# A change to a kernel

A Trainium2 kernel in raw Bass. Each change is traced through the code before it is run; then its result is given, and at the end why.

## The inputs

The reference program's inputs, by name, type and shape:

~~~text
L0_attn_x: float32 [4, 512, 128]
L0_attn_W_dq: float32 [64, 128]
L0_attn_W_uq: float32 [128, 64]
L0_attn_W_dkv: float32 [64, 128]
L0_attn_W_uk: float32 [128, 64]
L0_attn_W_uv: float32 [128, 64]
L0_attn_W_o: float32 [128, 128]
L0_ffn_router_w: float32 [128, 8]
L0_ffn_w0_kernel: float32 [8, 128, 688]
L0_ffn_w1_kernel: float32 [8, 128, 688]
L0_ffn_wo_kernel: float32 [8, 688, 128]
L1_attn_Wq: float32 [128, 128]
L1_attn_Wk: float32 [128, 128]
L1_attn_Wv: float32 [128, 128]
L1_attn_Wo: float32 [128, 128]
L1_attn_bo: float32 [128]
L1_ffn_Wr1: float32 [128, 32]
L1_ffn_br1: float32 [32]
L1_ffn_Wr2: float32 [32, 8]
L1_ffn_br2: float32 [8]
L1_ffn_Ws1: float32 [128, 512]
L1_ffn_bs1: float32 [512]
L1_ffn_Ws2: float32 [512, 128]
L1_ffn_bs2: float32 [128]
L1_ffn_We1: float32 [8, 128, 512]
L1_ffn_be1: float32 [8, 512]
L1_ffn_We2: float32 [8, 512, 128]
L1_ffn_be2: float32 [8, 128]
~~~

## The kernel

This version passes the check below. Parts that the changes do not touch are left out, as marked.

~~~python
from contextlib import ExitStack
import concourse.bass as bass
from concourse import mybir
F32 = mybir.dt.float32
F32R = mybir.dt.float32r
F16 = mybir.dt.float16
U32 = mybir.dt.uint32
I32 = mybir.dt.int32
BF16 = mybir.dt.bfloat16
ALU = mybir.AluOpType
ACT = mybir.ActivationFunctionType
AX = mybir.AxisListType.X
P = 128
BATCH, SEQ, C = 4, 512, 128
TOK = BATCH * SEQ
TILES = TOK // P
QT = SEQ // P
BLOCKS = TOK // 512
EPS = 1e-5
G, E = 8, 8
GTOK = TOK // G
CAP = (int(2.0 * GTOK / E) + 3) // 4 * 4
HID0 = 688
HCH = -(-HID0 // P)
# ... lines 25 to 29 left out
SLOTS = E * CAP
# ... lines 31 to 43 left out
ICH = HID1 // P
E1 = E + 1
RH = C // 4
RING = 8
POOL_HEADS = 4
TOP = 2
STATIC = E
SLOTS1 = 256
SPARE = TOP * TOK // SLOTS1 - 1
# ... lines 53 to 73 stand in the diff
QUADS = NH // 4
UNITS = BATCH * QUADS
ATTENTION_NORMS = (BLOCKS + 2, BLOCKS + 3)
SCALE = float(HD) ** -0.5
NEG = -1e30
# ... lines 79 to 88 left out
SPLIT_ORDER = [("up", e) for e in range(EARLY)] + [("router", 0), ("up", E)] + [("up", e) for e in range(EARLY, E)] + \
              [("down", E)] + [("down", e) for e in range(E)]
FIRST_DOWN = SPLIT_ORDER.index(("down", E))
SPLITS = len(SPLIT_ORDER)
# ... lines 93 to 96 left out
CONST_AT = {}
# ... lines 98 to 130 left out
    def step(self, ins):
        self.need(self.mark(ins))
# ... lines 133 to 144 left out
def program(nc, a, const, out):
    ctx = ExitStack()
    with ctx:
# ... lines 148 to 151 left out
        def over(name, under, skip, shape, dt):
            return nc.alloc_sbuf_tensor_at(name, shape, dt, offset=where[under] + skip)
# ... lines 154 to 158 left out
        def const_part(name, rows=P):
            lo, hi = CONST_AT[name]
            return K[0:rows, lo:hi]
        IDENT, IOTA = const_part("ident"), const_part("iota")
# ... lines 163 to 170 left out
        X = sb("X", [P, TILES, C])
        normed = sb("normed", [P, 2 * TOK])
# ... lines 173 to 175 left out
        unused = sb("unused", [1, 1])
# ... lines 177 to 185 left out
        lg, ex, raw, eq, key, m1, rest, m2, place = [te("r_" + n) for n in
# ... lines 187 to 190 left out
        w1t, w2t, e2t, dent = [tt("t_" + n) for n in "w1 w2 e2 den".split()]
# ... lines 192 to 197 left out
        wide = sb("wide", [P, TILES, SLOTS])
        wide_r = over("wide_r", "wide", 0, [P, TILES, SLOTS], F32R)
        cmb = sb("cmb", [P, 4, SLOTS])
# ... lines 201 to 205 left out
        ei = sb("ei", [P, E, G, CAP])
        eo = sb("eo", [P, G, E, CAP])
# ... lines 208 to 218 left out
        be1c = sb("be1c", [P, E1, ICH])
        be2c = sb("be2c", [P, E1])
        u1 = sb("u1", [P, E1, HID1])
        d1 = sb("d1", [P, E1, ICH, C])
        u1l = over("u1_low", "u1", 0, [P, E1, HID1], F32R)
        d1l = over("d1_low", "d1", 0, [P, E1, ICH, C], F32R)
        ei_l = over("ei_low", "d1", 0, [P, E, G, CAP], F32R)
        u1h = over("u1_high", "aarena", 0, [P, E1, HID1], F32R)
        d1h = over("d1_high", "warena", 0, [P, E1, ICH, C], F32R)
        eo_f = eo[:, :, :, :].rearrange("p g e c -> p (g e c)")
        h1 = eo_f[0:RH + 1, 0:TOK]
# ... lines 230 to 241 stand in the diff
        x_t = over("x_rows", "ei", 12288, [P, X_RING, ROWS1, C], F32)
# ... lines 243 to 249 stand in the diff
        spare_dl = [over(f"spare_dl{n}", u, o + 6144, [P, ICH, C], F32R) for n, (u, o) in enumerate(spare_at)]
        m_b = sb("m_b", [P, TILES + 1, E], BF16)
        pos_f, a_f, b_f = [sb(n, [P, PAIRS1]) for n in ("pos_f", "a_f", "b_f")]
        pos_u, a_u, b_u = [sb(n, [P, PAIRS1], U32) for n in ("pos_u", "a_u", "b_u")]
        idx_u = sb("idx_u", [P, TABLE], U32)
        spares, spare_from, spare_to, spare_off = [sb(n, [P, E]) for n in ("spares", "spare_from", "spare_to", "spare_off")]
        pre = sb("pre", [P, E, E])
        spare_m, spare_m2 = [sb(n, [P, SPARE, E]) for n in ("spare_m", "spare_m2")]
        spare_w = sb("spare_w", [P, SPARE, ICH, E])
        spare_f = sb("spare_f", [P, SPARE])
        spare_e = sb("spare_e", [P, SPARE], I32)
        be1o = sb("be1o", [P, SPARE, ICH])
        be2o = sb("be2o", [P, SPARE])
        xn_d = nc.dram_tensor("xn_d", (TOK, C), F32).ap()
        y_d = nc.dram_tensor("y_d", ((STATIC + SPARE) * SLOTS1, C), F32).ap()
        awk, at = {}, 0
        for n, rows, cols in (("dq", KVL, C), ("uq", C, KVL), ("dkv", KVL, C), ("uk", C, KVL), ("uv", C, KVL),
                              ("o", C, C), ("q1", C, C), ("k1", C, C), ("v1", C, C), ("o1", C, C),
                              ("uqT", KVL, C), ("woT0", C, C), ("mqT", C, C), ("keffT", KVL, C), ("veff", KVL, C),
                              ("be1_rows", E1 * ICH, P), ("be2_rows", E1, C)):
# ... lines 270 to 307 left out
        B = [pairs[n // 2][:, n % 2, :] for n in range(8)]
# ... lines 309 to 314 left out
        table = B[4][:, (2 * TILES + 1) * E:(2 * TILES + 1) * E + TABLE]
# ... lines 316 to 321 left out
        x_in, ident_in, const_in, aw_in, f0_in, f1_in, consts_up, zeros_up, x_out = [
            sem(n) for n in "x_in ident_in const_in aw_in f0_in f1_in consts_up zeros_up x_out".split()]
        vec_self, pool_self = sem("vec_self"), sem("pool_self")
        prep_ps, prep_sb = sem("prep_ps"), sem("prep_sb")
        ln = sems("ln", "var std xn xt_ps xt xl")
# ... lines 327 to 333 stand in the diff
        PH = [sems("f0a", F0), sems("at0", AT), sems("f0b", F0),
              sems("f1", F1), sems("at1", MX)]
        PH.append(dict(PH[3]))
        for half, s in enumerate(PH):
            s["half"] = half
            s["split"] = {3: 0, 5: 1}.get(half)
# ... lines 340 to 347 stand in the diff
        for r in range(X_RING):
            PER1[f"xg{r}"] = 16 * ROWS1 * len(range(r, STATIC + SPARE, X_RING))
        for r in range(SPARE_RING):
            PER1[f"sw{r}"] = 64 * len(range(r, SPARE, SPARE_RING))
        def n1(s, name, n):
            return n + s["pass1"] * PER1[name]
# ... lines 354 to 356 left out
        x_turned = B[4][:, 0:SLOTS1]
# ... lines 358 to 376 left out
        def _(sp):
            sp.dma_start(IDENT, const[:, 0:P]).then_inc(ident_in, 16)
            xv = a["L0_attn_x"].rearrange("b (t p) c -> p (b t) c", p=P)
            for q in range(4):
                sp.dma_start(X[:, 4 * q:4 * q + 4, :], xv[:, 4 * q:4 * q + 4, :]).then_inc(x_in, 16)
# ... lines 382 to 389 left out
            sp.dma_start(be1_rows[0:E * ICH, :], a[f1 + "be1"].rearrange("e (c p) -> (e c) p", p=P)).then_inc(aw_in, 16)
# ... lines 391 to 407 left out
            def experts(s):
# ... lines 409 to 411 left out
                with sp.Fori(0, E // 2 - 1) as i:
                    for n in range(2):
                        sp.wait_ge(s["up"], HCH * (2 * i + n + 1))
                        load_up(n, 2 * i + n + 2)
                        sp.wait_ge(s["down"], 2 * i + n + 1)
# ... lines 417 to 422 left out
            def mixing(s):
                with sp.Fori(0, BATCH) as i:
# ... lines 425 to 431 left out
                    sp.dma_start(o_rows[:, bass.ds(4 * i, 4), :], rows.rearrange("(t p c) -> p t c", p=P, c=C))\
                      .then_inc(s["rows"], 16)
            def mixture1(s):
                for q in range(BLOCKS):
                    sp.wait_ge(ln["xn"], TILES * s["half"] + 4 * q + 4)
                    sp.dma_start(xn_d.rearrange("(t p) c -> p t c", p=P)[:, 4 * q:4 * q + 4, :], XN[:, 4 * q:4 * q + 4, :])\
                      .then_inc(s["xn_out"], 16)
                def spare_weights(i):
                    r = i % SPARE_RING
                    e = sp.value_load(spare_e[0:1, i:i + 1], min_val=0, max_val=E - 1)
                    for dst, src in ((spare_uh, u1h), (spare_ul, u1l)):
                        sp.dma_start(dst[r][:, :].bitcast(F32), src[:, bass.ds(e, 1), :].rearrange("p e h -> p (e h)").bitcast(F32))\
                          .then_inc(s[f"sw{r}"], 16)
                    for dst, src in ((spare_dh, d1h), (spare_dl, d1l)):
                        sp.dma_start(dst[r][:, :, :].rearrange("p c o -> p (c o)").bitcast(F32),
# ... lines 447 to 470 stand in the diff
            sp.dma_start(u1[:, 0:E, :], a[f1 + "We1"].rearrange("e c i -> c e i")).then_inc(f1_in, 16)
            sp.dma_start(u1[:, E, :], a[f1 + "Ws1"]).then_inc(f1_in, 16)
            maxima(PH[1])
            sp.wait_ge(PH[0]["down"], E)
            experts(PH[2])
            sp.wait_ge(PH[2]["up"], HCH * E)
# ... lines 477 to 482 left out
            for q in range(4):
                sp.wait_ge(PH[5]["x"], n1(PH[5], "x", q + 1))
                sp.dma_start(out.rearrange("b (t p) c -> p (b t) c", p=P)[:, 4 * q:4 * q + 4, :],
                             X[:, 4 * q:4 * q + 4, :]).then_inc(x_out, 16)
            sp.wait_ge(x_out, 64)
        @block.gpsimd
        def _(pool):
# ... lines 490 to 496 left out
            def token_low(s):
                for q in range(BLOCKS):
                    pool.wait_ge(mx0["xh"], BLOCKS * s["pass"] + q + 1)
# ... lines 500 to 503 left out
            def first_low(s):
                pool.wait_ge(mx0["gates"], s["pass"] + 1)
                pool.wait_ge(mx0["wh"], SPLITS0 * (E * s["pass"] + 1))
                for k, hc in WHOLE0:
                    ins = pool.tensor_tensor(w_l[0][:, k, hc], w_f[0][:, k, hc], w_h[:, k, hc].bitcast(F32), ALU.subtract)
                ins.then_inc(mx0["wl"], SPLITS0)
# ... lines 510 to 544 left out
            def values(s):
                def fill(b, j):
                    pool.tensor_copy(va[j][:, :, :, 0:HD],
                                     vtok[:, bass.ds(4 * b, 4), 4 * HD * j:4 * HD * (j + 1)]
                                     .rearrange("p t (r d) -> p t r d", r=4)).then_inc(s["va"], 1)
                pool.wait_ge(s["v"], 4)
                for j in range(4):
                    ins = pool.memset(va[j][:, :, :, :], 0.0)
                ch.step(ins)
                for j in range(4):
                    pool.memset(va[j][:, :, :, HD:HD + 1], 1.0)
                for j in range(4):
                    fill(0, j)
                with pool.Fori(0, 3) as i:
                    for j in range(4):
                        pool.wait_ge(s["pv"], 4 * i + j + 1)
                        fill(i + 1, j)
                inverse_root(0, TILES - QT, ATTENTION_NORMS[0])
                inverse_root(TILES - QT, TILES, ATTENTION_NORMS[1])
            def mixing(s):
                def products(u, j):
# ... lines 566 to 568 left out
                    pool.tensor_tensor(*head_products(q_t[:, j, :], j, NH - POOL_HEADS, NH), ALU.mult).then_inc(s["prod"], 1)
                def weigh(u, j):
                    pool.wait_ge(s["ex"], u + 1)
# ... lines 572 to 577 left out
                def step(u, j, first=False, last=False):
                    if not last:
                        products(u + 1, (j + 1) % 4)
                    if not first:
                        weigh(u - 1, (j + 3) % 4)
# ... lines 583 to 592 left out
            def bias_row(s):
                pool.memset(h1[RH:RH + 1, :], 1.0).then_inc(s["ones_row"], 1)
            def split_weights():
                for n in range(EARLY, SPLITS):
                    full, hi, lo = expert_weights(n)
# ... lines 598 to 601 left out
                    if n == EARLY + 6:
                        pool.wait_ge(PH[2]["eot_ps"], G)
                        pool.wait_ge(split_l, n)
                        bias_row(PH[3])
                        pool.wait_ge(PH[3]["ones_row"], 1)
                    pool.tensor_tensor(lo, full, hi.bitcast(F32), ALU.subtract).then_inc(split_l, 1)
                pool.wait_ge(split_l, SPLITS)
            def mixture1(s):
# ... lines 610 to 619 stand in the diff
                    if v >= X_RING:
                        pool.wait_ge(s["xt"], n1(s, "xt", v - X_RING + 1))
                    for k in range(ROWS1):
                        at = ROWS1 * TILE_ORDER[v] + k
                        pool.indirect_dma_start(x_t[:, v % X_RING, k, :], None, xn_d[:, :],
                                                bass.IndirectOffsetOnAxis(ap=idx_u[:, at:at + 1], axis=0))\
                            .then_inc(s[f"xg{v % X_RING}"], 16)
                pool.wait_ge(s["y_out0"], n1(s, "y_out0", 16 * -(-(STATIC + SPARE) // 2)))
                pool.wait_ge(s["y_out1"], n1(s, "y_out1", 16 * ((STATIC + SPARE) // 2)))
                for g in range(GROUPS1):
                    if g >= 4:
                        pool.wait_ge(s["got"], n1(s, "got", g - 3))
                    for n in range(4):
                        col = TILES * (n % 2) + 2 * g + n // 2
                        pool.indirect_dma_start(yk[:, g % 4, n, :], None, y_d[:, :],
                                                bass.IndirectOffsetOnAxis(ap=pos_u[:, col:col + 1], axis=0))\
                            .then_inc(s[f"yg{g % 4}"], 16)
# ... lines 637 to 648 left out
        def _(act):
# ... lines 650 to 662 left out
            def high_weights(first, last):
                for n in range(first, last):
                    full, hi, _ = expert_weights(n)
# ... lines 666 to 668 left out
            def take(k):
                dst, rows, cols = prepared[k]
                act.wait_ge(prep_ps, k + 1)
                src = B[k % 2][0:rows, 0:cols]
                if k in repeated:
                    src = src.rearrange("p (h d) -> p h d", h=NH).unsqueeze(2).to_broadcast([P, NH, 3, HD])
                act.activation(dst, src, ACT.Copy).then_inc(prep_sb, 1)
            def mixture0(s, first):
# ... lines 677 to 700 left out
                act.sem_inc(s["eo"], 2)
# ... lines 702 to 719 left out
                def pair(i, first=False, last=False):
                    for n in range(2):
                        for c in range(HCH):
                            m = HSZ[c]
                            k = 2 * HCH * i + HCH * n + c
                            ring = (HCH * n + c) % RING0
                            act.wait_ge(s["up"], k + 1)
                            act.activation(hid0_f[0:m, ring, :], B[c % 2][0:m, :], ACT.Gelu_apprx_tanh).then_inc(s["gelu"], 1)
# ... lines 728 to 730 left out
                def hidden_high(k, ring, m):
                    act.wait_ge(s["hid"], k + 3)
                    act.activation(hid0_h[0:m, ring, :], hid0_f[0:m, ring, :], ACT.Copy).then_inc(mx0["hh"], 1)
# ... lines 734 to 748 left out
            def mixture1(s):
                norm(s)
                for q in range(BLOCKS):
                    act.wait_ge(s["h1_ps"], n1(s, "h1_ps", q + 1))
                    act.activation(h1[0:RH, 512 * q:512 * q + 512], B[6 + q % 2][0:RH, :], ACT.Relu,
                                   bias=br1c[:, 0:1]).then_inc(s["h1"], 1)
                act.wait_ge(s["shifted"], n1(s, "shifted", 1))
                act.activation(gates_p, lg[:, :, :], ACT.Exp).then_inc(s["ex"], 1)
                def bias(w, c):
                    i = spare_of(w)
                    return be1c[:, static_of(w), c:c + 1] if i is None else be1o[:, i, c:c + 1]
                def hidden(w, c):
                    k = ICH * w + c
                    ring = k % RING
# ... lines 763 to 798 stand in the diff
            def attention(s):
                norm(s)
                def hi(n, k):
                    act.wait_ge(s["a_full"], n + 1)
                    if isinstance(n, int) and 2 <= n < 6:
                        act.wait_ge(s["a_free"], n - 1)
                    act.activation(qk_hi[:, k, :], B[projected(n)], ACT.Identity, bias=(K_ONE if k else 0.0)).then_inc(s["a_hi"], 1)
                def max_hi(n, u, j):
# ... lines 807 to 809 left out
                    act.activation(nm[:, 0, :], B[6][0:4, :], ACT.Identity, scale=-1.0).then_inc(s["nm_hi"], 1)
                def step(u, j, base, do):
                    n = base
                    for x in range(8):
                        kt, rp = x // 2, x % 2
                        q0 = P * kt
                        act.wait_ge(s["st"], 8 * u + x + 1)
                        act.activation(pt[:, kt, 2 * rp:2 * rp + 2, q0:SEQ], pairs[1 + rp][:, :, q0:SEQ],
                                       ACT.Exp, scale=SCALE).then_inc(s["exp"], 1)
                        if x in (0, 4) and "a" in do:
                            hi(n, x // 4)
                            n += 1
                        if x == 1 and "o" in do:
                            act.wait_ge(s["pv"], u)
                            act.activation(osb, B[7], ACT.Copy).then_inc(s["os"], 1)
                        if x == 2 and "m" in do:
                            max_hi(n, u + 1, (j + 1) % 4)
                            n += 1
# ... lines 828 to 843 left out
            def mixing(s):
# ... lines 845 to 857 left out
                def turned(b):
# ... lines 859 to 889 left out
        def _(dve):
# ... lines 891 to 901 left out
            parts = 0
# ... lines 903 to 919 left out
            def norm(s):
                for q in range(BLOCKS):
                    dve.wait_ge(ln["xt"], BLOCKS * s["half"] + q + 1)
                    cols = slice(512 * q, 512 * q + 512)
# ... lines 924 to 928 left out
                dve.tensor_tensor(lg[:, :, :], lps, bc(top[:, :]), ALU.subtract).then_inc(s["shifted"], 1)
# ... lines 930 to 943 left out
            def mixture0(s, first):
# ... lines 945 to 983 left out
                def pair(i, first=False):
                    for n in range(2):
                        for c in range(HCH):
                            m = HSZ[c]
                            k = 2 * HCH * i + HCH * n + c
                            ring = (HCH * n + c) % RING0
# ... lines 990 to 1010 left out
            def add_half(s, q, ps):
                dve.wait_ge(s["out"], q + 1)
                xq = X[:, 4 * q:4 * q + 4, :].rearrange("p t c -> p (t c)")
# ... lines 1014 to 1019 left out
            def places1(s):
# ... lines 1021 to 1042 left out
                for n in range(0, PAIRS1, OH_CHUNK):
# ... lines 1044 to 1051 left out
                    dve.tensor_tensor(oh_b[:, part, :], every(COLS, P), each(b_p[:, part], P), ALU.is_equal).then_inc(s["oh"], 1)
                dve.wait_ge(s["table"], n1(s, "table", 1))
                dve.tensor_copy(idx_u[:, :], table).then_inc(s["idx"], 1)
            def spares1(s):
# ... lines 1056 to 1069 left out
                ch.step(dve.tensor_tensor(spare_m[:, :, :], spare_m[:, :, :], row(be2c[:, 0:E]), ALU.mult))
                dve.tensor_reduce(be2o[:, :], spare_m[:, :, :], AX, ALU.add).then_inc(s["spare"], 1)
            def mixture1(s):
# ... lines 1073 to 1075 left out
                ch.step(dve.scalar_tensor_tensor(gates_p, m1[:, :, :], -2.0, gates_p, ALU.mult, ALU.add))
                first_max(gates_p, gate2, m2[:, :, :], key_p, key_p)
                dve.tensor_tensor(m_b[:, 0:TILES, :], m1[:, :, :], m2[:, :, :], ALU.add).then_inc(s["m"], 1)
                dve.tensor_tensor(e2t[:, :], gate1[:, :], gate2[:, :], ALU.subtract).then_inc(s["dlt"], 1)
                places1(s)
                spares1(s)
                def low(w, c):
# ... lines 1083 to 1158 stand in the diff
                        if q > 0:
                            norm_apply(4 * q - 4, 4 * q, parts)
                        norm_stats(4 * q, 4 * q + 4)
                if more:
                    norm_apply(TILES - 4, TILES, parts)
            def attention(s):
                def split(n, u, j, k):
# ... lines 1166 to 1168 left out
                    dve.scalar_tensor_tensor(dst[j], qk_hi[:, k, :].bitcast(F32), lo, B[projected(n)], ALU.mult, ALU.add)\
                       .then_inc(s["a_free"], 1)
                def max_lo(n, u, j):
                    dve.wait_ge(s["nm_hi"], u + 1)
                    dve.scalar_tensor_tensor(nm[:, 1, :], B[6][0:4, :], -1.0, nm[:, 0, :].bitcast(F32),
                                             ALU.mult, ALU.subtract).then_inc(s["nm"], 1)
# ... lines 1175 to 1187 left out
                def heads_out(n, u):
# ... lines 1189 to 1194 left out
                    dve.tensor_tensor(otmp[:, :, :], o[:, :, 0:HD], rec, ALU.mult).then_inc(s["a_free"], 1)
                def heads_add(n, u, b, j):
                    dve.wait_ge(s["a_free"], n + 1)
                    o4 = otmp[:, :, :].rearrange("p (t r) d -> p t (r d)", r=4)
                    cols = slice(4 * HD * j, 4 * HD * (j + 1))
                    xs = X[:, bass.ds(4 * b, 4), cols]
                    dve.tensor_tensor(xs, xs, o4, ALU.add).then_inc(s["heads"], 1)
                def step(u, b, j, base, do, stats_of=None):
                    n = base
                    for x in range(8):
                        if "b" in do:
                            maxima(u + 2, (j + 2) % 4, MAX_FIRST[x])
                        if x == 7 and "o" in do:
                            heads_add(n - 1, u - 1, b if j else b - 1, (j + 3) % 4)
                        if x in (1, 5) and "a" in do:
                            split(n, u + 3, (j + 3) % 4, x // 4)
                            n += 1
                        if x == 3 and "m" in do:
                            max_lo(n, u + 1, (j + 1) % 4)
                            n += 1
                            if stats_of is not None:
                                dve.wait_ge(s["heads"], 13)
                                norm_stats(*stats_of)
                        if x == 6 and "o" in do:
                            heads_out(n, u - 1)
                            n += 1
                        if "b" in do and x in MAX_SECOND:
                            maxima(u + 2, (j + 2) % 4, MAX_SECOND[x])
# ... lines 1223 to 1236 left out
                done = TILES - QT
# ... lines 1238 to 1246 left out
            def mixing(s):
# ... lines 1248 to 1281 left out
                def add_out(b):
                    dve.wait_ge(s["out_ps"], b + 1)
                    xq = X[:, bass.ds(4 * b, 4), :].rearrange("p t c -> p (t c)")
# ... lines 1285 to 1320 left out
        def _(pe):
# ... lines 1322 to 1332 left out
            def give(k):
                need, lhsT, rhs = gives[k]
                _, rows, cols = prepared[k]
# ... lines 1336 to 1355 left out
            def parts(out, wh, wl, xh, xl, start=True, stop=True):
                pe.matmul(out, wh, xh, start=start, stop=False)
                pe.matmul(out, wh, xl, start=False, stop=False)
                return pe.matmul(out, wl, xh, start=False, stop=stop)
            def mixture0(s, first):
# ... lines 1361 to 1400 left out
                def down(i, n, c):
                    if c == 0:
                        pe.wait_ge(s["eo"], 2 * i + n + 1)
                    if c in (0, HCH - 1):
                        pe.wait_ge(mx0["ol"], 2 * (E * s["pass"] + 2 * i + n) + 1 + (c > 0))
                    pe.wait_ge(mx0["rest"], HCH * (E * s["pass"] + 2 * i + n) + c + 1)
                    m = HSZ[c]
                    ring = (HCH * n + c) % RING0
                    ins = parts(B[DOWN0[n]], wo_h[0:m, n, c, :], wo_l[n][0:m, c, :], hid0_h[0:m, ring, :], hid0_l[0:m, ring, :],
                                start=(c == 0), stop=(c == HCH - 1))
                    if c == HCH - 1:
                        ins.then_inc(s["down"], 1)
# ... lines 1413 to 1443 left out
                pe.wait_ge(s["eo"], E + 2)
# ... lines 1445 to 1465 left out
            def mixture1(s):
                norm(s)
                def logits(q):
                    if q == 0:
                        pe.wait_ge(s["ones_row"], n1(s, "ones_row", 1))
                    pe.wait_ge(s["h1"], n1(s, "h1", q + 1))
                    for t in range(4 * q, 4 * q + 4):
                        ins = pe.matmul(B[4][:, E * t:E * t + E], h1[:, P * t:P * t + P], wr2[:, :], start=True, stop=True)
                    return ins
                pe.wait_ge(split_l, EARLY + 1)
                for q in range(BLOCKS):
                    pe.wait_ge(ln["xt"], BLOCKS * s["half"] + q + 1)
                    pe.wait_ge(ln["xl"], BLOCKS * s["split"] + q + 1)
                    if q >= 2:
                        pe.wait_ge(s["h1"], n1(s, "h1", q - 1))
                    cols = slice(512 * q, 512 * q + 512)
                    parts(B[6 + q % 2][0:RH, :], wr1_h[:, :], wr1_l[:, :], XTH[:, cols], XTL[:, cols]).then_inc(s["h1_ps"], 1)
                    if q > 0:
# ... lines 1484 to 1495 stand in the diff
                    if w > 0:
                        pe.wait_ge(s["silu"], n1(s, "silu", k - ICH + 1))
                    x2 = inputs(w, c)
                    h = slice(P * c, P * c + P)
                    i = spare_of(w)
                    if i is None:
                        e = static_of(w)
                        wh, wl = u1h[:, e, h], u1l[:, e, h]
                    else:
                        r = i % SPARE_RING
# ... lines 1506 to 1561 stand in the diff
                    for t in range(TILES):
                        later = m_b[:, t, :].unsqueeze(1).to_broadcast([P, TILES - t, E])
# ... lines 1564 to 1601 stand in the diff
                for _ in range(n):
                    pe.matmul(B[7], ident_b[:, :], ident_b[:, :].unsqueeze(1).to_broadcast([P, 4, P]), start=True, stop=True)
            def attention(s):
                norm(s)
                pe.wait_ge(prep_sb, len(gives))
                pe.wait_ge(ln["xt"], BLOCKS * (s["half"] + 1))
# ... lines 1608 to 1665 left out
                def step(u, b, j, base, do):
                    n = base
                    pe.wait_ge(s["a_free"], base)
                    pe.wait_ge(s["nm_dma"], 32 * (u + 1))
                    for x in range(8):
                        scores(u, j, x, (u + 2, (j + 2) % 4, MAX_FIRST[x]) if "b" in do else None)
                        if x == 0 and "a" in do:
                            project(n, b + 1 if j else b, (j + 3) % 4, 0)
                            n += 1
                        if x == 2 and "m" in do:
                            max_rows(n, u + 1, (j + 1) % 4)
                            n += 1
                        if x == 4 and "a" in do:
                            project(n, b + 1 if j else b, (j + 3) % 4, 1)
                            n += 1
                        if x == 6 and "o" in do:
                            heads_turn(n, u - 1)
                            n += 1
                        if "b" in do and x in MAX_SECOND:
                            rows(u + 2, (j + 2) % 4, MAX_SECOND[x])
                        if x < 2 and "o" in do:
                            weigh(u - 1, (j + 3) % 4, *WEIGH_LAST[x])
                        if x > 2:
                            weigh(u, j, *WEIGH[x - 3])
# ... lines 1690 to 1782 left out
~~~

## The check

Each version is built for the chip and then run in the instruction-level simulator with its race detector on. The run must end, and the outputs must be finite and agree with the reference within bounds. A version can fail by a data race, a semaphore race, a deadlock, NaN or inf, wrong values, a read of memory that it has not written, or a refusal by the build. The simulator fills memory that was never written with NaN and refuses most reads of bytes that still belong to an earlier tile.

## Change 1, to the kernel above

~~~diff
--- before.py
+++ after.py
@@ -53,21 +53,20 @@
 ROWS1 = SLOTS1 // P
 X_RING = 4
 TABLE = (STATIC + SPARE) * SLOTS1 // P
-UNITS1 = BLOCKS + STATIC + SPARE
+TILES1 = STATIC + SPARE
+UNITS1 = TILES1 + TOK // SLOTS1
 TILE_ORDER = [0, 1] + [v for n in range(6) for v in (STATIC + 2 * n, STATIC + 2 * n + 1, 2 + n)] + list(range(STATIC + 12, STATIC + SPARE))
-FIRST_SPARE = BLOCKS + TILE_ORDER.index(STATIC)
+FIRST_SPARE = TILE_ORDER.index(STATIC)
 def spare_of(w):
-    v = TILE_ORDER[w - BLOCKS] if w >= BLOCKS else 0
+    v = TILE_ORDER[w] if w < TILES1 else 0
     return v - STATIC if v >= STATIC else None
 def static_of(w):
-    return E if w < BLOCKS else TILE_ORDER[w - BLOCKS]
-def width(w):
-    return 512 if w < BLOCKS else SLOTS1
+    return TILE_ORDER[w] if w < TILES1 else E
 PAIRS1 = TOP * TILES
-POOL_UNITS = BLOCKS
 OH_CHUNK = 8
 SPARE_RING = 4
 GROUPS1 = 8
+GATHERED_AT = {TILES1 + 3: 0, TILES1 + 5: 1, TILES1 + 6: 2}
 NH = 16
 HD = C // NH
 KVL = 64
@@ -230,12 +229,11 @@
         wide_f = wide[:, :, :].rearrange("p t s -> p (t s)")
         def wide_part(k, n):
             return wide_f[:, 1024 * k:1024 * k + n]
-        hid_h = over("hid_high", "wide", 0, [P, RING, 512], F32R)
-        hid_f = over("hid_full", "wide", 4 * RING * 512, [P, RING, 512], F32)
-        hid_l = over("hid_low", "wide", 4 * RING * 512, [P, RING, 512], F32R)
+        hid_h = over("hid_high", "wide", 0, [P, RING, SLOTS1], F32R)
+        hid_f = over("hid_full", "wide", 4 * RING * SLOTS1, [P, RING, SLOTS1], F32)
+        hid_l = over("hid_low", "wide", 4 * RING * SLOTS1, [P, RING, SLOTS1], F32R)
         ei_f = ei[:, :, :, :].rearrange("p e g c -> p (e g c)")
-        shared_t = cmb[:, :, :]
-        yk = over("y_rows", "cmb", 0, [P, 4, 4, C], F32)
+        yk = over("y_rows", "eo", 0, [P, 4, 4, C], F32)
         oh_b = over("slot_in", "ei", 0, [P, PAIRS1, P], F16)
         oh_a = over("slot_block", "ei", 8192, [P, PAIRS1, TABLE], F16)
         y_t = over("y_turned", "ei", 0, [P, 2, ROWS1, C], F32)
@@ -243,7 +241,7 @@
         xh = over("x_high", "ei", 18432, [P, 3, SLOTS1], F32R)
         xl = over("x_low", "ei", 21504, [P, 3, SLOTS1], F32R)
         y_s = over("y_cols", "ei", 4096, [P, 2, SLOTS1], F32)
-        spare_at = [("normed", 0), ("normed", 4 * TOK), ("cmb", 0), ("eo", 8192)]
+        spare_at = [("normed", 0), ("eo", 0), ("wide", 8 * RING * SLOTS1), ("eo", 8192)]
         spare_uh = [over(f"spare_uh{n}", u, o, [P, HID1], F32R) for n, (u, o) in enumerate(spare_at)]
         spare_ul = [over(f"spare_ul{n}", u, o + 2048, [P, HID1], F32R) for n, (u, o) in enumerate(spare_at)]
         spare_dh = [over(f"spare_dh{n}", u, o + 4096, [P, ICH, C], F32R) for n, (u, o) in enumerate(spare_at)]
@@ -327,7 +325,7 @@
         split_h, split_l, d1_in = sem("split_h"), sem("split_l"), sem("d1_in")
         mx0 = sems("mx0", "xh xlo w_in0 w_in1 wo_in0 wo_in1 wh wl oh ol m1 p1 m1c p2 gates gt cmb ei el hh rest")
         F0 = ("logits shifted ex disp disp_ps up gelu hid down eo eot_ps eot ct_ps ct out x")
-        F1 = ("xn_out ones_row h1_ps h1 logits shifted ex m ranked oh table idx spare dlt tanh up silu hi rest_s rest down "
+        F1 = ("xn_out ones_row h1_ps h1 logits shifted ex m ranked oh table idx spare dlt tanh up silu hi rest down "
               "sh xg0 xg1 xg2 xg3 xt xh xl ys turned taken y_out0 y_out1 sw0 sw1 sw2 sw3 yg0 yg1 yg2 yg3 got x")
         AT = ("v_ps v va a_full a_hi a_free mx_ps mx nm_hi nm nm_dma st exp pv os heads")
         MX = "qkv_ps qkv prod made sc_ps sub ex pv_free pv o o_out rows ot_ps ot out_ps x"
@@ -340,8 +338,8 @@
             s["pass"] = {0: 0, 2: 1}.get(half)
             s["pass1"] = {3: 0, 5: 1}.get(half)
         PER1 = dict(xn_out=64, ones_row=1, h1_ps=4, h1=4, logits=1, shifted=1, ex=1, m=1, ranked=1, oh=PAIRS1 // OH_CHUNK, table=1, idx=1,
-                    spare=1, dlt=1, tanh=1, up=ICH * UNITS1, silu=ICH * UNITS1, hi=UNITS1 - POOL_UNITS, rest_s=ICH * POOL_UNITS,
-                    rest=ICH * (UNITS1 - POOL_UNITS), down=UNITS1, sh=BLOCKS, xt=STATIC + SPARE, xh=STATIC + SPARE, xl=STATIC + SPARE,
+                    spare=1, dlt=1, tanh=1, up=ICH * UNITS1, silu=ICH * UNITS1, hi=TILES1,
+                    rest=ICH * UNITS1, down=UNITS1, sh=UNITS1 - TILES1, xt=STATIC + SPARE, xh=STATIC + SPARE, xl=STATIC + SPARE,
                     ys=STATIC + SPARE, turned=UNITS1, taken=UNITS1,
                     y_out0=16 * -(-(STATIC + SPARE) // 2), y_out1=16 * ((STATIC + SPARE) // 2),
                     yg0=128, yg1=128, yg2=128, yg3=128, got=GROUPS1, x=BLOCKS)
@@ -447,24 +445,21 @@
                                      src[:, bass.ds(e, 1), :, :].rearrange("p e c o -> p (e c o)").bitcast(F32))\
                           .then_inc(s[f"sw{r}"], 16)
                 def y_rows(v):
-                    sp.wait_ge(s["taken"], n1(s, "taken", BLOCKS + v + 1))
+                    sp.wait_ge(s["taken"], n1(s, "taken", v + 1))
                     rows = slice(SLOTS1 * TILE_ORDER[v], SLOTS1 * (TILE_ORDER[v] + 1))
                     sp.dma_start(y_d[rows, :].rearrange("(s p) c -> p s c", p=P), y_t[:, v % 2, :, :])\
                       .then_inc(s[f"y_out{v % 2}"], 16)
                 sp.wait_ge(s["spare"], n1(s, "spare", 1))
                 sp.wait_ge(s["xn_out"], n1(s, "xn_out", 16 * BLOCKS))
                 sp.wait_ge(ln["xt_ps"], BLOCKS * (s["half"] + 1))
-                spare_weights(0)
-                sp.wait_ge(s["up"], n1(s, "up", ICH * BLOCKS))
-                spare_weights(1)
                 sp.wait_ge(s["logits"], s["pass1"] + 1)
-                spare_weights(3)
-                sp.wait_ge(s["turned"], n1(s, "turned", BLOCKS))
-                spare_weights(2)
-                for v in range(STATIC + SPARE):
-                    done = spare_of(BLOCKS + v)
+                sp.wait_ge(split_l, SPLITS)
+                for i in range(SPARE_RING):
+                    spare_weights(i)
+                for v in range(TILES1):
+                    done = spare_of(v)
                     if done is not None and done + SPARE_RING < SPARE:
-                        sp.wait_ge(s["down"], n1(s, "down", BLOCKS + v + 1))
+                        sp.wait_ge(s["down"], n1(s, "down", v + 1))
                         spare_weights(done + SPARE_RING)
                     y_rows(v)
             experts(PH[0])
@@ -610,10 +605,6 @@
                 if s["pass1"] == 1:
                     pool.wait_ge(ln["xt"], BLOCKS * s["half"] + 1)
                     bias_row(s)
-                for k in range(POOL_UNITS * ICH):
-                    pool.wait_ge(s["silu"], n1(s, "silu", k + 1))
-                    pool.tensor_tensor(hid_l[:, k % RING, :], hid_f[:, k % RING, :],
-                                       hid_h[:, k % RING, :].bitcast(F32), ALU.subtract).then_inc(s["rest_s"], 1)
                 pool.wait_ge(s["idx"], n1(s, "idx", 1))
                 pool.wait_ge(s["xn_out"], n1(s, "xn_out", 16 * BLOCKS))
                 for v in range(STATIC + SPARE):
@@ -763,36 +754,34 @@
                     act.wait_ge(s["up"], n1(s, "up", k + 1))
                     if w == FIRST_SPARE and c == 0:
                         act.wait_ge(s["spare"], n1(s, "spare", 1))
-                    n = width(w)
-                    ins = act.activation(hid_f[:, ring, 0:n], B[c][:, 0:n], ACT.Silu, bias=bias(w, c))
-                    if w < POOL_UNITS or c + 1 < ICH:
-                        ins = act.activation(hid_h[:, ring, 0:n], B[c][:, 0:n], ACT.Silu, bias=bias(w, c))
+                    ins = act.activation(hid_f[:, ring, :], B[c][:, 0:SLOTS1], ACT.Silu, bias=bias(w, c))
+                    if w >= TILES1 or c + 1 < ICH:
+                        ins = act.activation(hid_h[:, ring, :], B[c][:, 0:SLOTS1], ACT.Silu, bias=bias(w, c))
                     ins.then_inc(s["silu"], 1)
-                def shared(i):
-                    act.wait_ge(s["down"], n1(s, "down", i + 1))
-                    act.activation(shared_t[:, i, :], B[6 + i % 2], ACT.Identity, bias=be2c[:, E:E1]).then_inc(s["sh"], 1)
+                def shared(w):
+                    act.wait_ge(s["down"], n1(s, "down", w + 1))
+                    act.wait_ge(s["turned"], n1(s, "turned", w - 1))
+                    act.activation(y_s[:, w % 2, :], B[6 + w % 2][:, 0:SLOTS1], ACT.Identity, bias=be2c[:, E:E1])\
+                       .then_inc(s["sh"], 1)
                 def inputs(w):
-                    act.wait_ge(s["xt"], n1(s, "xt", w - BLOCKS + 1))
-                    if w - BLOCKS >= 3:
+                    act.wait_ge(s["xt"], n1(s, "xt", w + 1))
+                    if w >= 3:
                         act.wait_ge(s["up"], n1(s, "up", ICH * (w - 2)))
                     act.activation(xh[:, w % 3, :], x_turned, ACT.Copy).then_inc(s["xh"], 1)
-                for w in range(BLOCKS):
+                act.wait_ge(s["dlt"], n1(s, "dlt", 1))
+                act.activation(e2t[:, :], e2t[:, :], ACT.Tanh, scale=0.25).then_inc(s["tanh"], 1)
+                act.activation(unused[:, :], IDENT[0:1, 0:1], ACT.Silu)
+                inputs(0)
+                for w in range(UNITS1):
                     for c in range(ICH):
                         hidden(w, c)
-                    if w > 0:
+                        if w == 0 and c == 1:
+                            inputs(1)
+                        if c == (3 if w == 0 else 1) and w + 2 < TILES1:
+                            inputs(w + 2)
+                    if w > TILES1:
                         shared(w - 1)
-                    if w == 1:
-                        act.wait_ge(s["dlt"], n1(s, "dlt", 1))
-                        act.activation(e2t[:, :], e2t[:, :], ACT.Tanh, scale=0.25).then_inc(s["tanh"], 1)
-                shared(BLOCKS - 1)
-                inputs(BLOCKS)
-                for w in range(BLOCKS, UNITS1):
-                    for c in range(ICH):
-                        hidden(w, c)
-                        if w == BLOCKS and c == 1:
-                            inputs(BLOCKS + 1)
-                        if c == (3 if w == BLOCKS else 1) and w + 2 < UNITS1:
-                            inputs(w + 2)
+                shared(UNITS1 - 1)
                 if s["half"] + 1 < len(PH):
                     for q in range(BLOCKS):
                         norm_std(4 * q, 4 * q + 4)
@@ -1083,76 +1072,78 @@
                     k = ICH * w + c
                     ring = k % RING
                     dve.wait_ge(s["silu"], n1(s, "silu", k + 1))
-                    if c == ICH - 1:
-                        dve.wait_ge(s["hi"], n1(s, "hi", w - POOL_UNITS + 1))
-                    n = width(w)
-                    dve.tensor_tensor(hid_l[:, ring, 0:n], hid_f[:, ring, 0:n], hid_h[:, ring, 0:n].bitcast(F32),
+                    if c == ICH - 1 and w < TILES1:
+                        dve.wait_ge(s["hi"], n1(s, "hi", w + 1))
+                    dve.tensor_tensor(hid_l[:, ring, :], hid_f[:, ring, :], hid_h[:, ring, :].bitcast(F32),
                                       ALU.subtract).then_inc(s["rest"], 1)
                 def high(w):
                     k = ICH * w + ICH - 1
                     dve.wait_ge(s["silu"], n1(s, "silu", k + 1))
-                    n = width(w)
-                    dve.tensor_copy(hid_h[:, k % RING, 0:n], hid_f[:, k % RING, 0:n]).then_inc(s["hi"], 1)
+                    dve.tensor_copy(hid_h[:, k % RING, :], hid_f[:, k % RING, :]).then_inc(s["hi"], 1)
                 def bias(w):
                     i = spare_of(w)
                     return be2c[:, static_of(w):static_of(w) + 1] if i is None else be2o[:, i:i + 1]
                 def expert_out(w):
                     dve.wait_ge(s["down"], n1(s, "down", w + 1))
-                    if w - BLOCKS >= 2:
+                    if w >= 2:
                         dve.wait_ge(s["turned"], n1(s, "turned", w - 1))
                     if w == FIRST_SPARE:
                         dve.wait_ge(s["spare"], n1(s, "spare", 1))
                     dve.tensor_scalar(y_s[:, w % 2, :], B[6 + w % 2][:, 0:SLOTS1], bias(w), None, ALU.add).then_inc(s["ys"], 1)
                 def take(w):
                     dve.wait_ge(s["turned"], n1(s, "turned", w + 1))
-                    if w < BLOCKS:
-                        xq = X[:, 4 * w:4 * w + 4, :].rearrange("p t c -> p (t c)")
-                        dve.scalar_tensor_tensor(xq, B[5], 0.5, xq, ALU.mult, ALU.add).then_inc(s["taken"], 1)
+                    if w >= TILES1:
+                        t = ROWS1 * (w - TILES1)
+                        xq = X[:, t:t + ROWS1, :].rearrange("p t c -> p (t c)")
+                        dve.scalar_tensor_tensor(xq, B[5][:, 0:SLOTS1], 0.5, xq, ALU.mult, ALU.add).then_inc(s["taken"], 1)
                         return
-                    v = w - BLOCKS
-                    if v >= 2:
-                        dve.wait_ge(s[f"y_out{v % 2}"], n1(s, f"y_out{v % 2}", 16 * (v // 2)))
-                    dve.tensor_copy(y_t[:, v % 2, :, :].rearrange("p s c -> p (s c)"), B[5][:, 0:SLOTS1]).then_inc(s["taken"], 1)
+                    if w >= 2:
+                        dve.wait_ge(s[f"y_out{w % 2}"], n1(s, f"y_out{w % 2}", 16 * (w // 2)))
+                    dve.tensor_copy(y_t[:, w % 2, :, :].rearrange("p s c -> p (s c)"), B[5][:, 0:SLOTS1]).then_inc(s["taken"], 1)
                 def inputs(w):
-                    dve.wait_ge(s["xh"], n1(s, "xh", w - BLOCKS + 1))
+                    dve.wait_ge(s["xh"], n1(s, "xh", w + 1))
                     dve.tensor_tensor(xl[:, w % 3, :], x_turned, xh[:, w % 3, :].bitcast(F32), ALU.subtract).then_inc(s["xl"], 1)
                 def lows(w, between):
                     for c in range(ICH):
-                        if c == ICH - 1:
+                        if c == ICH - 1 and w < TILES1:
                             high(w)
                         low(w, c)
-                        if c == 1 and between < UNITS1:
+                        if c == 1 and between < TILES1:
                             inputs(between)
+                def gathered(g):
+                    dve.wait_ge(s["taken"], n1(s, "taken", TILES1 + g + 1))
+                    dve.wait_ge(s[f"yg{g % 4}"], n1(s, f"yg{g % 4}", 64 * (g // 4 + 1)))
+                    for k, w in enumerate((w1t, w2t)):
+                        for n in range(2):
+                            t = 2 * g + n
+                            ins = dve.scalar_tensor_tensor(X[:, t, :], yk[:, g % 4, 2 * n + k, :], w[:, t:t + 1], X[:, t, :],
+                                                           ALU.mult, ALU.add)
+                        if k == 0:
+                            ch.step(ins)
+                    ins.then_inc(s["got"], 1)
                 dve.wait_ge(s["tanh"], n1(s, "tanh", 1))
                 dve.tensor_scalar(w1t[:, :], e2t[:, :], 0.25, 0.25, ALU.mult, ALU.add)
                 ch.step(dve.tensor_scalar(w2t[:, :], e2t[:, :], -0.25, 0.25, ALU.mult, ALU.add))
-                for w in range(BLOCKS):
-                    take(w)
-                inputs(BLOCKS)
-                lows(BLOCKS, BLOCKS + 1)
-                inputs(BLOCKS + 2)
-                for w in range(BLOCKS, UNITS1):
-                    if w > BLOCKS:
+                inputs(0)
+                lows(0, 1)
+                inputs(2)
+                for w in range(UNITS1):
+                    if 0 < w <= TILES1:
                         expert_out(w - 1)
+                    if w == TILES1:
+                        take(w - 1)
                     if w + 1 < UNITS1:
                         lows(w + 1, w + 3)
-                    if w > BLOCKS:
+                    if w > 0 and w != TILES1:
                         take(w - 1)
-                expert_out(UNITS1 - 1)
+                    if w in GATHERED_AT:
+                        gathered(GATHERED_AT[w])
                 take(UNITS1 - 1)
-                dve.wait_ge(s["taken"], n1(s, "taken", UNITS1))
                 more = s["half"] + 1 < len(PH)
                 for q in range(BLOCKS):
                     for g in (2 * q, 2 * q + 1):
-                        dve.wait_ge(s[f"yg{g % 4}"], n1(s, f"yg{g % 4}", 64 * (g // 4 + 1)))
-                        for k, w in enumerate((w1t, w2t)):
-                            for n in range(2):
-                                t = 2 * g + n
-                                ins = dve.scalar_tensor_tensor(X[:, t, :], yk[:, g % 4, 2 * n + k, :], w[:, t:t + 1], X[:, t, :],
-                                                               ALU.mult, ALU.add)
-                            if k == 0:
-                                ch.step(ins)
-                        ins.then_inc(s["got"], 1)
+                        if g not in GATHERED_AT.values():
+                            gathered(g)
                     dve.wait_ge(s["got"], n1(s, "got", 2 * q + 2))
                     dve.sem_inc(s["x"], 1)
                     if more:
@@ -1484,12 +1475,12 @@
                         logits(q - 1)
                 logits(BLOCKS - 1).then_inc(s["logits"], 1)
                 def inputs(w, c):
-                    if w < BLOCKS:
-                        cols = slice(512 * w, 512 * w + 512)
+                    if w >= TILES1:
+                        cols = slice(SLOTS1 * (w - TILES1), SLOTS1 * (w - TILES1) + SLOTS1)
                         return XTH[:, cols], XTL[:, cols]
                     if c == 0:
-                        pe.wait_ge(s["xh"], n1(s, "xh", w - BLOCKS + 1))
-                        pe.wait_ge(s["xl"], n1(s, "xl", w - BLOCKS + 1))
+                        pe.wait_ge(s["xh"], n1(s, "xh", w + 1))
+                        pe.wait_ge(s["xl"], n1(s, "xl", w + 1))
                     return xh[:, w % 3, :], xl[:, w % 3, :]
                 def up(w, c):
                     k = ICH * w + c
@@ -1506,56 +1497,45 @@
                         if c == 0:
                             pe.wait_ge(s[f"sw{r}"], n1(s, f"sw{r}", 64 * (i // SPARE_RING + 1)))
                         wh, wl = spare_uh[r][:, h], spare_ul[r][:, h]
-                    parts(B[c][:, 0:width(w)], wh, wl, *x2).then_inc(s["up"], 1)
+                    parts(B[c][:, 0:SLOTS1], wh, wl, *x2).then_inc(s["up"], 1)
+                def y_ready(w):
+                    if w < TILES1:
+                        pe.wait_ge(s["ys"], n1(s, "ys", w + 1))
+                    else:
+                        pe.wait_ge(s["sh"], n1(s, "sh", w - TILES1 + 1))
                 def down(w, c):
                     k = ICH * w + c
                     ring = k % RING
                     if c == 0 and w >= 2:
-                        if w - 2 < BLOCKS:
-                            pe.wait_ge(s["sh"], n1(s, "sh", w - 1))
-                        else:
-                            pe.wait_ge(s["ys"], n1(s, "ys", w - 1 - BLOCKS))
-                    if w < POOL_UNITS:
-                        pe.wait_ge(s["rest_s"], n1(s, "rest_s", k + 1))
-                    else:
-                        pe.wait_ge(s["rest"], n1(s, "rest", k - ICH * POOL_UNITS + 1))
+                        y_ready(w - 2)
+                    pe.wait_ge(s["rest"], n1(s, "rest", k + 1))
                     if spare_of(w) is None:
                         e = static_of(w)
                         wh, wl = d1h[:, e, c, :], d1l[:, e, c, :]
                     else:
                         r = spare_of(w) % SPARE_RING
                         wh, wl = spare_dh[r][:, c, :], spare_dl[r][:, c, :]
-                    n = width(w)
-                    ins = parts(B[6 + w % 2][:, 0:n], wh, wl, hid_h[:, ring, 0:n], hid_l[:, ring, 0:n],
+                    ins = parts(B[6 + w % 2][:, 0:SLOTS1], wh, wl, hid_h[:, ring, :], hid_l[:, ring, :],
                                 start=(c == 0), stop=(c == ICH - 1))
                     if c == ICH - 1:
                         ins.then_inc(s["down"], 1)
                 def turn(w):
-                    if w < BLOCKS:
-                        pe.wait_ge(s["sh"], n1(s, "sh", w + 1))
-                        src = shared_t[:, w, :]
-                    else:
-                        pe.wait_ge(s["ys"], n1(s, "ys", w - BLOCKS + 1))
-                        src = y_s[:, w % 2, :]
+                    y_ready(w)
                     if w > 0:
                         pe.wait_ge(s["taken"], n1(s, "taken", w))
-                    for k in range(width(w) // P):
-                        ins = pe.transpose(B[5][:, P * k:P * k + P], src[:, P * k:P * k + P], IDENT)
+                    for k in range(ROWS1):
+                        ins = pe.transpose(B[5][:, P * k:P * k + P], y_s[:, w % 2, P * k:P * k + P], IDENT)
                     ins.then_inc(s["turned"], 1)
                 def turn_in(w):
-                    v = w - BLOCKS
-                    r = v % X_RING
-                    pe.wait_ge(s[f"xg{r}"], n1(s, f"xg{r}", 16 * ROWS1 * (v // X_RING + 1)))
-                    if v == 0:
+                    r = w % X_RING
+                    pe.wait_ge(s[f"xg{r}"], n1(s, f"xg{r}", 16 * ROWS1 * (w // X_RING + 1)))
+                    if w == 0:
                         pe.wait_ge(s["idx"], n1(s, "idx", 1))
                     else:
-                        pe.wait_ge(s["xl"], n1(s, "xl", v))
+                        pe.wait_ge(s["xl"], n1(s, "xl", w))
                     for k in range(ROWS1):
                         ins = pe.transpose(x_turned[:, P * k:P * k + P], x_t[:, r, k, :], IDENT)
                     ins.then_inc(s["xt"], 1)
-                pe.wait_ge(split_l, FIRST_DOWN + 1)
-                for c in range(ICH):
-                    up(0, c)
                 def rank():
                     pe.wait_ge(s["m"], n1(s, "m", 1))
                     pe.matmul(ranks, upper_b[:, :], m_b[:, :, :], start=True, stop=False, skip_group_check=True)
@@ -1564,38 +1544,30 @@
                         ins = pe.matmul(ranks[:, t + 1:TILES + 1, :], ones_b[:, :], later, start=False, stop=(t == TILES - 1),
                                         skip_group_check=True)
                     ins.then_inc(s["ranked"], 1)
-                for c in range(ICH):
-                    up(1, c)
-                    if c == 2:
-                        rank()
-                    down(0, c)
-                for w in range(1, BLOCKS):
-                    for c in range(ICH):
-                        if w + 1 < BLOCKS:
-                            up(w + 1, c)
-                        down(w, c)
+                rank()
                 for n in range(PAIRS1):
                     if n % OH_CHUNK == 0:
+                        if n > 0:
+                            busy(4)
                         pe.wait_ge(s["oh"], n1(s, "oh", n // OH_CHUNK + 1))
                     ins = pe.matmul(table, oh_b[:, n, :], oh_a[:, n, :], start=(n == 0), stop=(n == PAIRS1 - 1),
                                     skip_group_check=True)
                 ins.then_inc(s["table"], 1)
-                for w in range(BLOCKS):
-                    turn(w)
+                busy(10)
                 pe.wait_ge(split_l, SPLITS)
-                turn_in(BLOCKS)
+                turn_in(0)
                 for c in range(ICH):
-                    up(BLOCKS, c)
+                    up(0, c)
                     if c % 2:
-                        turn_in(BLOCKS + 1 + c // 2)
-                for w in range(BLOCKS, UNITS1):
+                        turn_in(1 + c // 2)
+                for w in range(UNITS1):
                     for c in range(ICH):
                         if w + 1 < UNITS1:
                             up(w + 1, c)
                         down(w, c)
-                        if c == 1 and w + 3 < UNITS1:
+                        if c == 1 and w + 3 < TILES1:
                             turn_in(w + 3)
-                        if c == 3 and w > BLOCKS:
+                        if w > 0 and c == (1 if w == TILES1 else 3):
                             turn(w - 1)
                 turn(UNITS1 - 1)
             def busy(n):
~~~

### Trace

1. The diff, hunk by hunk.
- Constants: `TILES1` = 8 + 15 = 23, `UNITS1` = 23 + 8 = 31. Expert tiles are units 0–22 and shared units are 23–30, all 256 wide.
- Overlays: `hid_h/f/l` shrink inside `wide`. `yk` moves from `cmb` to `eo` 0. Spare ring 1 moves to `eo` 0 and ring 2 to `wide` 16384.
- Semaphores: `rest_s` goes; `hi`, `rest` and `sh` are recounted.
- sp: the first four spare loads follow `logits` and `split_l`.
- pool: the low-part loop is removed.
- act, dve, pe: the unit order is reversed, `gathered` runs at units 26, 28 and 29, and `busy` is added in B[7].

2. Counts. `rest`: `low` runs for 31 units × ICH, and PER1 is `ICH * UNITS1`. `hi`: `high` runs only for w < 23, and PER1 is 23. `sh`: shared runs for w = 23..30, which is 8 = `UNITS1 - TILES1`. `taken` and `turned` are 31 each. `got` is 8: groups 0, 1, 2 early, then 3..7. All agree.

3. Does the DVE/PE order at the seam lock? At DVE w=23: `expert_out(22)`, `take(22)`, `lows(24)`. `take(22)` needs `turned` 23, which `turn(22)` gives in PE's w=23 at c=1. Before it PE runs `up(24,0)`, `down(23,0)`, `up(24,1)`, `down(23,1)`. The downs need `rest` of unit 23, made by `lows(23)` at DVE w=22. The ups need `silu` of unit 23 from ACT, which needs only `up`. `turn(22)` needs `ys` 23, from `expert_out(22)` just before. No cycle here. At w=24 `lows(25)` comes first, then `take(23)`, with `turn(23)` at c=3 needing `sh` 1. ACT calls `shared(23)` after `hidden(24)`, whose ups come before that turn in PE order. `take(23)` follows `lows(25)`, which needs ACT `hidden(25)`, whose ups PE issues in its own w=24 loop; up to c=3 those ups precede `turn(23)` and wait only on `silu` of unit 24. Closes.

4. Can the early gather lock? `gathered(0)` runs at w=26. It waits `taken` 24 (met by `take(23)`) and `yg0` 64, which is four DMAs of 16. Pool issues those after `y_out0` and `y_out1` for all 23 tiles, which need `taken` 23; that was given at w=23. Nothing in that chain needs DVE past w=26. Groups 4 and up wait `got` g−3, and groups are consumed in order. Closes.

5. y_s and PSUM. `shared(w)` writes `y_s[:, w % 2]` after `turned` w−1, meaning unit w−2 has been transposed, and that unit used the same slot. B[6 + w%2] is reused by `down(w)` after `y_ready(w-2)`. B[5]: `turn(w)` waits `taken` w. `busy` writes B[7]: its last printed reader is ACT's Relu for q=3, and `logits(BLOCKS-1)` waits `h1` 4 before `rank` on PE. `x_turned` in B[4] comes after `idx`, so after `table` is read. These close.

6. The hid ring. RING is 8, and the ring is ICH=4 slots per unit, as `h1`-free spare parts of 2048 bytes (512 columns) indicate. `hid_h` takes `wide` 0–8192 and `hid_f`/`hid_l` 8192–16384. Ring 2 takes 16384–24576 of `wide`, whose size is 16·512·4 = 32768. A write of slot k by unit w follows `up(w,c)`, which PE issues after every `down(w-2)`; the Trainium skill (TensorE page) states that matmuls complete in program order. Closes.

7. Sizes around `eo`. GTOK = 256, so CAP = 64. As a cross-check, the old `shared_t[:, i, :]` took a full 512-column bank, so SLOTS = 512. `ei` is 8·8·64·4 = 16384 bytes and `eo` is 16384.
Overlays named on `ei`: `oh_b` 0–8192, `oh_a` 8192–11136, `x_t` 12288–16384. Then `xh = over("x_high", "ei", 18432, [P, 3, SLOTS1]...)` covers 18432–21504 and `xl` 21504–24576. Both start beyond the end of `ei`.

8. Where do `xh` and `xl` lie, then? `over` adds the skip to `where[under]`, and the next `sb` line after `ei` is `eo = sb("eo", ...)`. The body of `sb` is left out. If it places buffers in order, `ei`+16384 is `eo`+0, so `xh` is `eo` 2048–5120 and `xl` is `eo` 5120–8192. The old ring 3 started at `("eo", 8192)`, exactly where `xl` ends, which fits that layout. The old table used nothing of `eo` 0–8192 for spares or `yk`; within `mixture1`, besides `xh` and `xl`, only `h1` was there, and it is last read by `logits`, before any `xt`.

9. What now shares those bytes? Ring 1 at `("eo", 0)`: `spare_uh` 0–2048, `spare_ul` 2048–4096, `spare_dh` 4096–6144, `spare_dl` 6144–8192. So `spare_ul[1]` covers `xh` slots 0 and 1, `spare_dh[1]` covers `xh` slot 2 and `xl` slot 0, and `spare_dl[1]` covers `xl` slots 1 and 2.

10. Is there an order between them? sp issues `spare_weights(1)` after `spare`, `xn_out`, `xt_ps`, `logits` and `split_l`. ACT writes `xh` 0 after `xt` 1, from PE's `turn_in(0)`, which waits `split_l`, `xg0` and `idx`. Neither chain includes `sw1`. The first wait on `sw1` is PE's, in `up` for spare 1. TILE_ORDER is 0, 1, 8, 9, 2, ..., so spare 1 is unit 3. By then `inputs(0)`, `inputs(1)` and `inputs(2)` have been issued with no wait on that DMA. Thus ACT's `xh[:, 0, :]` write and DVE's `xl` write stand beside the DMA's write to the same bytes, with nothing between them. Even if the load finished first, each later `inputs(w)` would overwrite weights that spares 1, 5, 9 and 13 still need.

11. Remaining places. `yk` at `eo` 0–8192 is written only after every `y_out`, hence after the last expert read of `xh`, `xl` and ring 1 (`down` → `ys` → `turned` → `taken` → `y_out`). That is ordered. `spare_at[2]` in `wide` is clear of `hid`. Ring 0 at `normed` 0 keeps its `xt_ps` and `xn_out` waits. The shared units read `XTH`/`XTL` last; ring 1's move off `normed` 8192 suits that.

12. Weighing. The semaphore counts, the seam at unit 23 and the early gather all close. The overlap of spare ring 1 with `xh`/`xl` does not, provided `ei` and `eo` are adjacent, which the declaration order and the old 24576 / `eo` 8192 boundary indicate. It is met at the start of the first `mixture1`, before any output: an sp DMA write against an ACT or DVE write with no semaphore between. With the race detector on, the forecast is a data race, ahead of the wrong values that would follow.

Verdict before the run: it fails with a data race (chance of passing: 24 in 100).

### Result

The version read memory that it had not written, or went out of bounds.

~~~text
RuntimeError: Attempt to read data for sbuf tensor x_high_76 (id: 86) accessed memory that's potentially conflicting with
  - spare_ul1_84 (line 152, 
~~~

## Trying a fix

Steps 8 to 10 found this: x_high_76 (id: 86) is `xh`, and spare_ul1_84 is `spare_ul[1]`, set off by `("eo", 0)`. The message is cut after line 152. Ring 1 needs 8192 free bytes; `cmb`, vacated by `shared_t` and `yk`, likely has exactly that.

~~~diff
--- before.py
+++ after.py
@@ -242,5 +242,5 @@
         xl = over("x_low", "ei", 21504, [P, 3, SLOTS1], F32R)
         y_s = over("y_cols", "ei", 4096, [P, 2, SLOTS1], F32)
-        spare_at = [("normed", 0), ("eo", 0), ("wide", 8 * RING * SLOTS1), ("eo", 8192)]
+        spare_at = [("normed", 0), ("cmb", 0), ("wide", 8 * RING * SLOTS1), ("eo", 8192)]
         spare_uh = [over(f"spare_uh{n}", u, o, [P, HID1], F32R) for n, (u, o) in enumerate(spare_at)]
         spare_ul = [over(f"spare_ul{n}", u, o + 2048, [P, HID1], F32R) for n, (u, o) in enumerate(spare_at)]
~~~

Ring 1 then shares no byte with `xh` or `xl`, and ring 3 still starts where `xl` ends. `yk` stays at `eo` 0, ordered after the `y_out` waits. The load now enters `cmb` after `logits`, earlier than the old ring 2 did after `turned`; a left-out reader of `cmb` from `mixture0` could still race, though the norm chain likely orders it. The early gathers and `busy` have not yet been exercised, so a hidden second fault remains possible. Chance of passing: 77 in 100.

The patched version read memory that it had not written, or went out of bounds.

~~~text
RuntimeError: Attempt to read data for sbuf tensor xt_low_53 (id: 52) accessed memory that's potentially conflicting with
  - spare_uh1_80 (line 152, 
~~~

### A second try, on top of the first

The first try found the right fault, and `xh` no longer shows, but its patch fell short: `cmb` is not free. The message says that a read of xt_low_53 (id: 52), likely `XTL`, met spare_uh1_80, which is `spare_uh[1]` at `cmb` 0; it is cut after line 152. `XTL` therefore likely lies in `cmb`. The old order fits: `shared_t` filled it block by block after `down`, and ring 2 came after `turned`. With the shared units now last, `XTL` is read until unit 30. Ring 1 needs 8192 bytes that are free throughout. `wide` has 16 * 512 * 4 = 32768: the hid rings end at 16384 and ring 2 at 24576, so 24576 to 32768 remains. The old hid rings filled all of `wide` while `XTL` was in use.

~~~diff
--- before.py
+++ after.py
@@ -242,5 +242,5 @@
         xl = over("x_low", "ei", 21504, [P, 3, SLOTS1], F32R)
         y_s = over("y_cols", "ei", 4096, [P, 2, SLOTS1], F32)
-        spare_at = [("normed", 0), ("cmb", 0), ("wide", 8 * RING * SLOTS1), ("eo", 8192)]
+        spare_at = [("normed", 0), ("wide", 8 * RING * SLOTS1 + 8192), ("wide", 8 * RING * SLOTS1), ("eo", 8192)]
         spare_uh = [over(f"spare_uh{n}", u, o, [P, HID1], F32R) for n, (u, o) in enumerate(spare_at)]
         spare_ul = [over(f"spare_ul{n}", u, o + 2048, [P, HID1], F32R) for n, (u, o) in enumerate(spare_at)]
~~~

Ring 1 takes the last 8192 bytes of `wide`, which ends exactly at 32768, clear of ring 2, the hid rings, `xh`, `xl`, and `XTL`. Its load follows `logits` like ring 2's, so it enters `wide` under the same order; no count changes. The remaining risks are a left-out overlay in that quarter of `wide`, and the shared units, early gathers and second pass, which the two failures may not have reached. The placement arithmetic outweighs these. Chance of passing: 84 in 100.

The patched version passed the check.

The pass bears out `wide` 24576–32768 as a place for ring 1 (the patched version was not run on a chip). It cures the fault: the bytes no longer coincide, and no wait is added. Only that quarter of `wide` is given up; the new unit order and early gathers stay. Calling `cmb` free, and later placing `XTL` there, were guesses at left-out lines; the second message refutes the former and supports the latter. The first try was also wrong that `busy` had not been exercised: PE issues its `busy` calls before `turn_in(0)`, and every read of `xh` comes after that. No run tested `busy` or the early gathers alone.

## Why change 1 failed

The check refuses most reads of bytes that still belong to an earlier tile; that rule, from the check's text, decides the case. Before the change no spare used `eo` below 8192, so `xh` and `xl` could lie there. The same rule refused ring 1 in `cmb`. A chip would be harmed too (not run): an `inputs` that comes after a load can overwrite ring 1 weights that later units read.

The trace in hindsight. Steps 8 to 10 reached the right buffers and the right missing order; step 12 gave the wrong kind of failure: "With the race detector on, the forecast is a data race". It assumed, without checking, that the detector would be first to object.

Of the accesses to `xh` and `xl`, step 10 followed only the writes. It did not follow the read that comes next, `dve.tensor_tensor(xl[:, w % 3, :], x_turned, xh[:, w % 3, :].bitcast(F32), ALU.subtract)`, nor PE's `up` reading `xh`. The message, as printed, does not name the reading instruction; it may be either. Two names that share bytes made such a read the place to test the refusal against the race.

Step 6 gives a garbled reason for four slots per unit; the figure itself follows from `spare_ul` lying 2048 bytes after `spare_uh`, which is 512 columns, or four chunks of 128. The patched version passed with every semaphore count of the change as it was, which agrees with the counting in step 2.

To carry over. When a change moves an overlay into a buffer, list the byte range of every other overlay that can reach it, including those declared on the preceding buffer with offsets beyond its size. Then follow reads under each name as well as writes, since the check can refuse such a read instead of reporting a race. A buffer that two names have left is not thereby free: a third may still be read there.
